# A change to a kernel

A Trainium2 kernel in Tile. Each change is traced through the code before it is run; then its result is given, and at the end why.

## The inputs

From the reference program:

~~~python
kernel_name = 'mk_seq_preln_d1_jaxref_r4_86b858'
def setup_inputs(seed: int=0):
    np.random.seed(seed)
    _w = jnp.asarray
    def _L0_attn_setup():
        import math
        import jax, jax.numpy as jnp
        import numpy as np
        N_EMBD = 256
        N_HEAD = 16
        HEAD_DIM = N_EMBD // N_HEAD
        def alibi_slopes(n_heads):
            start = 2.0 ** (-2.0 ** (-(math.log2(n_heads) - 3)))
            return np.array([start * start ** i for i in range(n_heads)], dtype=np.float32)
        key = jax.random.key(seed)
        k1, k2, k3 = jax.random.split(key, 3)
        B, T, C = (2, 512, N_EMBD)
        x = jax.random.normal(k1, (B, T, C), dtype=jnp.float32)
        w_attn = jax.random.normal(k2, (3 * C, C), dtype=jnp.float32) * (1.0 / math.sqrt(C))
        w_proj = jax.random.normal(k3, (C, C), dtype=jnp.float32) * (1.0 / math.sqrt(C))
        return {'x': x, 'w_attn': w_attn, 'w_proj': w_proj}
    _L0_attn_in = _L0_attn_setup()
    def _L0_ffn_setup():
        import jax, jax.numpy as jnp
        import numpy as np
        H = 16
        E = 8
        EPS = 1e-05
        def _layernorm(x, g, b):
            mu = jnp.mean(x, axis=-1, keepdims=True)
            var = jnp.mean(jnp.square(x - mu), axis=-1, keepdims=True)
            return (x - mu) * jax.lax.rsqrt(var + EPS) * g + b
        key = jax.random.key(seed)
        T, B, C = (256, 8, 256)
        ks = jax.random.split(key, 12)
        s = 0.02
        return {'x': jax.random.normal(ks[0], (T, B, C), jnp.float32), 'in_proj_w': jax.random.normal(ks[1], (3 * C, C), jnp.float32) * s, 'in_proj_b': jnp.zeros((3 * C,), jnp.float32), 'out_w': jax.random.normal(ks[2], (C, C), jnp.float32) * s, 'out_b': jnp.zeros((C,), jnp.float32), 'ln1_g': jnp.ones((C,), jnp.float32), 'ln1_b': jnp.zeros((C,), jnp.float32), 'router_w': jax.random.normal(ks[3], (E, C), jnp.float32) * s, 'router_b': jnp.zeros((E,), jnp.float32), 'w1': jax.random.normal(ks[4], (E, C, C), jnp.float32) * s, 'b1': jnp.zeros((E, C), jnp.float32), 'w2': jax.random.normal(ks[5], (E, C, C), jnp.float32) * s, 'b2': jnp.zeros((E, C), jnp.float32), 'ln2_g': jnp.ones((C,), jnp.float32), 'ln2_b': jnp.zeros((C,), jnp.float32)}
    _L0_ffn_in = _L0_ffn_setup()
    _d = {'L0_attn_x': _L0_attn_in['x'], 'L0_attn_w_attn': _L0_attn_in['w_attn'], 'L0_attn_w_proj': _L0_attn_in['w_proj'], 'L0_ffn_in_proj_w': _L0_ffn_in['in_proj_w'], 'L0_ffn_in_proj_b': _L0_ffn_in['in_proj_b'], 'L0_ffn_out_w': _L0_ffn_in['out_w'], 'L0_ffn_out_b': _L0_ffn_in['out_b'], 'L0_ffn_ln1_g': _L0_ffn_in['ln1_g'], 'L0_ffn_ln1_b': _L0_ffn_in['ln1_b'], 'L0_ffn_router_w': _L0_ffn_in['router_w'], 'L0_ffn_router_b': _L0_ffn_in['router_b'], 'L0_ffn_w1': _L0_ffn_in['w1'], 'L0_ffn_b1': _L0_ffn_in['b1'], 'L0_ffn_w2': _L0_ffn_in['w2'], 'L0_ffn_b2': _L0_ffn_in['b2'], 'L0_ffn_ln2_g': _L0_ffn_in['ln2_g'], 'L0_ffn_ln2_b': _L0_ffn_in['ln2_b']}
    _x0 = _d['L0_attn_x']
    _d['L0_attn_x'] = jax.random.normal(jax.random.fold_in(jax.random.key(seed), 1), (4, 1024, 256), dtype=_x0.dtype)
    del _x0
    return _d
~~~

## The kernel

This version passes the check below. Parts that the changes do not touch are left out, as marked.

~~~python
import math
from contextlib import ExitStack
import concourse.bass as bass
import concourse.tile as tile
from concourse import mybir
from concourse._compat import with_exitstack
F32 = mybir.dt.float32
BF16 = mybir.dt.bfloat16
I32 = mybir.dt.int32
AF = mybir.ActivationFunctionType
ALU = mybir.AluOpType
AX = mybir.AxisListType
PSUM = bass.MemoryType.PSUM
P = 128
B, T, C = 4, 1024, 256
H, D, E = 16, 16, 8
S = 32
G = H // 4
NT = T // P
CC = C // P
QC = 512
EPS = 1e-5
W = 256
PC = W // P
NC = T // W
# ... lines 26 to 28 left out
N_COLUMNS = NT * B
# ... lines 30 to 45 left out
KQ_BUFS = 2
# ... lines 47 to 49 left out
SUMS_BY, INVERTED_BY, Y_BY, DIVIDED_BY, PROJECTED_BY = 7.0, 14.0, 18.0, 29.0, 31.0
EXP_ZERO = -126 * math.log(2.0)
IDENT, MASK_Q, MASK_K, K_ROWS, SLOPES, Q_ROW, IOTA, EARLIER = (
    0, P, 2 * P, 3 * P, 3 * P + T, 3 * P + T + G, 3 * P + T + G + 1, 3 * P + T + G + 1 + E,
# ... lines 54 to 58 left out
def general_layer(ctx: ExitStack, tc: tile.TileContext, x, wq, wk, wv, wp, w_in, w_out, w_r,
# ... lines 60 to 65 left out
    xs = [keep.tile([P, NT, C], F32, tag=f"x{b}", name=f"x{b}") for b in range(B)]
    x_in = lambda b: x[b].rearrange("(n p) c -> p n c", p=P)
    half = NT // 2
# ... lines 69 to 77 left out
    wq_sb = load("wq", wq, [P, CC, G * P], nc.scalar, pad)
    wk_sb = load("wk", wk, [P, CC, G * P], nc.scalar, pad)
# ... lines 80 to 82 left out
    wp_sb = load("wp", wp, [P, CC, C], into=pad)
# ... lines 84 to 99 left out
    def row(at, n=C):
        return row_sb[:, at:at + n]
    def normalised(dst, src, n, name):
        stats = small.tile([P, NT, 6], F32, tag="stats", name=f"stats_{name}")
        mv = small.tile([P, NT, 2], F32, tag="mv", name=f"mv_{name}")
        rstd = small.tile([P, NT], F32, tag="rstd", name=f"rstd_{name}")
# ... lines 106 to 122 left out
    with first as part:
# ... lines 124 to 130 left out
        for n in range(2):
            v = pad.tile([P, NT, H, S], F32, tag=f"v{n}", name=f"v{n}")
            nc.gpsimd.memset(v, 0.0)
            nc.gpsimd.memset(v[:, :, :, D:D + 1], 1.0)
            values.append(v)
            m = pad.tile([P, NT, P], F32, tag=f"low{n}", name=f"low{n}")
            nc.gpsimd.memset(m, 0.0)
            lowest.append(m)
        turned, ready = {}, {}
        def prepare(b):
# ... lines 141 to 153 left out
            for i in range(NT):
# ... lines 155 to 166 left out
        def largest(b, g):
# ... lines 168 to 191 left out
            part_low = small.tile([P, 2, NT, 4], F32, tag="part_low", name=f"low_{name}")
            nc.gpsimd.memset(part_low[:, 1, :half], 3e38)
            for i in range(NT):
# ... lines 195 to 230 left out
        def attend(b, g, ys):
# ... lines 232 to 234 left out
            for c in range(T // QC):
# ... lines 236 to 245 left out
                for kb in range(n_k):
                    own = kb >= half * c
                    off = (kb - half * c) * P if own else 0
                    for pair in range(2):
# ... lines 250 to 262 left out
                        waiting.append((kb, off, pair, pt))
# ... lines 264 to 268 left out
                yt = act.tile([P, QC], F32, tag="yt", name=f"yt_{name}")
                nc.scalar.copy(yt, pv)
                pm = ps_m.tile([P, 4, 4, S], F32, tag="m", name=f"yp_{name}")
                for i in range(4):
                    nc.tensor.transpose(
                        pm[:, i].rearrange("p j s -> p (j s)"), yt[:, i * P:(i + 1) * P], ident
# ... lines 275 to 286 left out
        def project(b, ys):
            for c in range(T // QC):
                yc = act.tile([P, CC, QC], F32, tag="yc", name=f"yc_{b}_{c}", bufs=1)
                flipped(yc, ys[c], ps_m, "m", f"ycp_{b}_{c}", nc.vector.tensor_copy)
                for i in range(half):
                    pm = ps_m.tile([P, QC], F32, tag="m", name=f"op_{b}_{c}")
                    for cc in range(CC):
                        nc.tensor.matmul(
                            pm[:, :C], yc[:, cc, i * P:(i + 1) * P], wp_sb[:, cc],
                            start=cc == 0, stop=cc == CC - 1,
                        )
                    at = xs[b][:, c * half + i]
                    nc.vector.tensor_tensor(at, at, pm[:, :C], ALU.add)
# ... lines 300 to 309 left out
        for b in range(B):
# ... lines 311 to 314 left out
            for g in range(G):
                nxt = ahead(b + (g + 1) // G, (g + 1) % G)
# ... lines 317 to 319 left out
            project(b, ys)
    with ExitStack() as part:
        wts = part.enter_context(pool("wts", 1))
        act = part.enter_context(pool("fact", 2))
# ... lines 324 to 335 left out
        state = [dict() for _ in range(NT)]
        def front(i):
# ... lines 338 to 417 left out
            before = act.tile([P, B, E, E], F32, tag="before", name=f"before_{i}", bufs=1)
# ... lines 419 to 447 left out
        def experts(i):
# ... lines 449 to 451 left out
            for e in range(E):
# ... lines 453 to 468 left out
                st["he"].append(he)
# ... lines 470 to 494 left out
        for _ in front(0):
            pass
        for i in range(NT):
            nxt = front(i + 1) if i + 1 < NT else iter(())
# ... lines 499 to 522 left out
def fast_layer(ctx: ExitStack, tc: tile.TileContext, odd, x, wq, wk, wv, wp, w_in, w_out, w_r,
               w1, b1, w2, b2, rows, consts, pick, out):
    halves = {}
    def span(ap):
        row = ap.ap[0][0]
        lo = ap.offset % row if row else ap.offset
        return ap.tensor.name, lo, lo + sum((n - 1) * step for step, n in list(ap.ap)[1:])
    def told(ins, operands):
        spans = [span(ap) for ap in operands]
        mine = [(seen, lo // QC) for name, lo, _ in spans for seen in [halves.get(name)] if seen]
        spans = [s for s in spans if s[0] not in halves]
        for seen, half in mine:
            for other, theirs in seen[1 - half]:
                if other.engine != ins.ins.engine and not any(
                    a == b and lo <= up and down <= hi
                    for a, lo, hi in spans for b, down, up in theirs
                ):
                    tc.declare_no_dep(ins.ins, other, reason="another bank of the pair")
            seen[half].append((ins.ins, spans))
    nc = Core(tc.nc, told)
    pool = lambda name, bufs, **k: tc.tile_pool(name=name, bufs=bufs, **k)
    keep = ctx.enter_context(pool("keep", 1))
    small = ctx.enter_context(pool("small", 4))
    dram = ctx.enter_context(pool("dram", 1, space=bass.MemoryType.DRAM))
    xpool = ctx.enter_context(pool("xpool", X_BUFS))
    fact = ctx.enter_context(pool("fact", 1))
    ends = ctx.enter_context(pool("ends", 1))
    ctx.enter_context(tc.manual_schedule())
    attention = ExitStack()
    pad = attention.enter_context(pool("pad", 1))
    act = attention.enter_context(pool("act", 1))
    probs = attention.enter_context(pool("probs", N_PROBS))
    ps_s = attention.enter_context(pool("ps_s", 1, space=PSUM))
    def const(name, shape, dtype=F32, into=keep):
        return into.tile(shape, dtype, tag=name, name=name)
    def load(name, src, shape, engine=nc.sync, into=keep):
        t = const(name, shape, into=into)
        engine.dma_start(t, src)
        return t
    half_of, n_pairs, taken = [], [0], []
    tail_banks = []
    def pair_of_banks(name):
        half_of.clear()
        n_pairs[0] += 1
        taken.append(n_pairs[0] % 4)
        return ps_s.tile([P, 2, QC], F32, tag=f"s{n_pairs[0] % 4}", name=name)
    def bank(name):
        if tail_banks:
            return tail_banks[0].tile([P, QC], F32, tag="m", name=name)
        if half_of:
            return half_of.pop()
        pair = pair_of_banks(name)
        halves[pair.tensor.name] = [], []
        half_of.append(pair[:, 1])
        return pair[:, 0]
    batches = [(c, b) for c in range(NC) for b in range(B)]
# ... lines 579 to 584 stand in the diff
        t = xpool.tile([P, PC, C], F32, tag="x", name=f"x_{c}_{b}")
        nc.sync.dma_start(
            t, x[b].rearrange("(n p) c -> p n c", p=P)[:, PC * c:PC * (c + 1)]
        )
        xs[c, b] = t
    low_con = load("low_con", consts[:, SLOPES:], [P, N_CONST - SLOPES], nc.scalar)
    con = lambda at, n=1: low_con[:, at - SLOPES:at - SLOPES + n]
    load_x(0)
    ident = load("ident", consts[:, IDENT:IDENT + P], [P, P], nc.scalar)
    slotted = fact.tile([P, 2, CC, G * P], F32, tag="qkv", name="slotted")
    nc.sync.dma_start(slotted[:, 0], wq)
    nc.scalar.dma_start(slotted[:, 1], wk)
    wv_sb = load("wv", wv, [P, CC, C], into=pad)
    load_x(1)
    load_x(2)
    q_by = const("q_by", [P, G])
    nc.vector.memset(q_by, 0.0)
    for j in range(4):
        r = j * S + D
        nc.scalar.dma_start(q_by[r + 1:r + 2], consts[r:r + 1, SLOPES:SLOPES + G])
    mask = fact.tile([P, P], F32, tag="sc", name="mask")
    nc.scalar.dma_start(mask, consts[:, MASK_Q:MASK_Q + P])
    wp_sb = load("wp", wp, [P, CC, C], into=ends)
    w_in_sb = const("w_in", [P, CC, 3 * C + E])
    nc.sync.dma_start(w_in_sb[:, :, :3 * C], w_in)
    w_out_sb = const("w_out", [P, CC, C + E])
    nc.sync.dma_start(w_out_sb[:, :, :C], w_out)
    w_r_sb = load("w_r", w_r, [P, CC, E])
    columns = const("columns", [P, 4, CC])
    for k, at in enumerate((G1, B1, B_OUT, B_IN + 2 * C)):
        nc.sync.dma_start(columns[:, k], rows[at:at + C].rearrange("(c p) -> p c", p=P))
    row_sb = load("rows", rows[G1:].partition_broadcast(P), [P, N_ROWS - G1])
    def row(at, n=C):
        return row_sb[:, at - G1:at - G1 + n]
    def wide(a):
        return a.unsqueeze(1).to_broadcast([P, B] + list(a.shape)[1:])
    minus_half = const("minus_half", [P, 1])
    nc.vector.memset(minus_half, -0.5)
    at_row = con(Q_ROW)
    number_i = const("number_i", [P, 1], I32)
    nc.gpsimd.iota(number_i, pattern=[[0, 1]], base=0, channel_multiplier=1)
    pos = fact.tile([P, T], F32, tag="pr", name="pos", bufs=2)
    nc.gpsimd.iota(
        pos, pattern=[[1, T]], base=-T // 2, channel_multiplier=0,
        allow_small_or_imprecise_dtypes=True,
    )
    q_pos = const("q_pos", [P, W], into=pad)
    nc.gpsimd.tensor_copy(q_pos, pos[:, :W])
    values = [const(f"v{n}", [P, NT, VS], into=pad) for n in range(2)]
    own_e_i = const("own_e_i", [P, 1], I32)
    nc.vector.tensor_single_scalar(own_e_i, number_i, E - 1, op=ALU.bitwise_and)
    nc.vector.tensor_single_scalar(number_i, number_i, S - 1, op=ALU.bitwise_and)
    number = const("number", [P, 1])
    nc.vector.tensor_copy(number, number_i)
    own_e = const("own_e", [P, 1])
# ... lines 640 to 642 left out
    at_block = const("at_block", [P, NT])
    steep = const("steep", [P, NT])
    for i in range(NT):
# ... lines 646 to 648 left out
    k_by = const("k_by", [P, G])
    nc.vector.tensor_scalar(other, at_row, 4.0, None, ALU.mult)
    nc.vector.tensor_scalar(k_by, con(SLOPES, G), other, None, ALU.mult)
    nc.vector.tensor_scalar(other, at_row, -1.0, 1.0, ALU.mult, ALU.add)
    slots = [const(f"slots{g}", [P, W + T], into=pad) for g in range(G)]
    def key_rows(g, lo, hi, engine):
        engine.tensor_scalar(
            slots[g][:, W + lo:W + hi], pos[:, lo:hi], k_by[:, g:g + 1], is_one, ALU.mult, ALU.add
        )
        if g == 0:
            for i in range(lo // P, hi // P):
                late = slots[g][:, W + i * P + P // 2:W + (i + 1) * P]
                engine.tensor_scalar(late, late, at_block[:, i:i + 1], None, ALU.add)
    def query_rows(c, g):
        qt = slots[g][:, :W]
        nc.vector.tensor_scalar(qt, q_pos, float(c * W), other, ALU.add, ALU.mult)
        nc.vector.tensor_scalar(qt, qt, at_row, q_by[:, g:g + 1], ALU.add, ALU.mult)
        if g == 0:
            for n in range(PC):
                early = qt[:, n * P:n * P + P // 2]
                i = PC * c + n
# ... lines 670 to 676 left out
        stats, mv, _ = tiles
# ... lines 678 to 680 left out
        _, mv, rstd = tiles
# ... lines 682 to 707 left out
    k_of = [dram.tile([C, W + T], F32, tag=f"k_{b}", name=f"k_{b}") for b in range(B)]
    v_of = [dram.tile([P, NT, VS], F32, tag=f"v_{b}", name=f"v_{b}") for b in range(B)]
    y_of, r_of = (
        [
            dram.tile(shape + [size * P], F32, tag=f"{name}_{u}", name=f"{name}_{u}")
            for u, (n, i, size) in enumerate(units)
        ]
        for name, shape in (("y", [G, P]), ("r", [H]))
    )
    all_sums = const("sums", [P, B * NT * H])
    sums, at = [], 0
    for n, i, size in units:
        sums.append(all_sums[:, at:at + size * H])
        at += size * H
    wqk = const("wqk", [P, 2, CC, C], into=pad)
    held = {}
    def x_norm(n, stage):
        c, b = batches[n]
        src = lambda i: xs[c, b][:, i]
        if stage == 0:
            held["norm", n] = norm_stats(src, PC, f"x_{n}", "_x")
        elif stage == 1:
            norm_root(held["norm", n][1], PC)
        else:
            xn = act.tile([P, PC, C], F32, tag="xn", name=f"xn_{n}")
            norm_apply(lambda i: xn[:, i], src, PC, *held.pop(("norm", n)), f"x_{n}")
            held["xn", n] = xn
    def turn(n):
        xn = held.pop(("xn", n))
        xt = act.tile([P, CC, W], F32, tag="xt", name=f"xt_{n}", bufs=2)
        pm = bank(f"xtp_{n}")
        for cc in range(CC):
            for i in range(PC):
                nc.tensor.transpose(
                    pm[:, cc * W + i * P:cc * W + (i + 1) * P],
# ... lines 743 to 745 left out
        held["xt", n] = xt
    def project_qk(n, half):
        c, b = batches[n]
        xt = held["xt", n]
        pm = bank(f"qkp_{n}_{half}")
        for k in range(2):
            for cc in range(CC):
                nc.tensor.matmul(
                    pm[:, k * W:(k + 1) * W], wqk[:, k, cc, half * P:(half + 1) * P],
                    xt[:, cc], start=cc == 0, stop=cc == CC - 1,
                )
        kq = act.tile([P, 2, W], F32, tag=f"kq{half}", name=f"kq_{n}_{half}", bufs=KQ_BUFS)
        nc.vector.tensor_copy(kq.rearrange("p k w -> p (k w)"), pm)
        rows_ = slice(half * P, (half + 1) * P)
        if c == 0:
            held["kq", n, half] = kq
            nc.sync.dma_start(k_of[b][rows_, :2 * W], kq.rearrange("p k w -> p (k w)"))
        else:
            own = k_of[b][rows_, :W]
            both = bass.AP(own.tensor, own.offset, [own.ap[0], ((c + 1) * W, 2), (1, W)])
            nc.sync.dma_start(both, kq)
    def value(n):
        c, b = batches[n]
        xt, vt = held.pop(("xt", n)), values[b % 2]
        pm = bank(f"vp_{n}")
        for i in range(PC):
# ... lines 772 to 776 left out
        own = vt[:, PC * c:PC * (c + 1)]
        nc.scalar.copy(
            own[:, :, 0:H * VD].rearrange("p n (h d) -> p n h d", d=VD)[:, :, :, 0:D],
            pm.rearrange("p (n h d) -> p n h d", n=PC, d=D),
        )
        (nc.sync if c else nc.scalar).dma_start(v_of[b][:, PC * c:PC * (c + 1)], own)
    def load_values(u):
        n, i, _ = units[u]
        c, b = batches[n]
        known = NT if i else PC * c
        if known:
            nc.sync.dma_start(values[b % 2][:, :known], v_of[b][:, :known])
    def fill_slots(u, g):
        n, i, _ = units[u]
        c, b = batches[n]
        if b == 0 and c and i == 0:
            query_rows(c, g)
        for j in range(4):
            at, row_ = slice(j * S, j * S + D), (4 * g + j) * D
            n_cols = W + (c + 1) * W
            src = k_of[b][row_:row_ + D, :n_cols]
            if c == 0:
                row_ = (4 * (g % 2) + j) * D
                src = held["kq", n, g // 2][row_:row_ + D].rearrange("p k w -> p (k w)")
            queue = nc.scalar if u == 0 and j % 2 else nc.sync
            queue.dma_start(slots[g][at, :n_cols], src)
    def blocks_of(u, r):
        n, i, size = units[u]
        first = batches[n][0] * PC + i
        some = QC // (size * P)
        return [
            (kb, max(0, kb - first) * P)
            for kb in range(some * r, min(some * (r + 1), first + size))
        ]
    def n_rounds(u):
        n, i, size = units[u]
        return -(-(batches[n][0] * PC + i + size) // (QC // (size * P)))
    def score(u, g, r):
        n, i, size = units[u]
        name = f"{u}_{g}_{r}"
        kt = slots[g][:, W:]
        qt = slots[g][:, i * P:(i + size) * P]
# ... lines 819 to 821 left out
        for kb, off in blocks_of(u, r):
            to = width + size * P - off
# ... lines 824 to 831 left out
        for pair in range(2):
# ... lines 833 to 836 left out
            pts.append(pt)
        if own:
            for pt in pts:
                blocks = pt.rearrange("p j (n q) -> p j n q", q=W)[:, :, :, 0:P]
                if size == 1:
                    blocks = pt[:, :, width - P:width].unsqueeze(2)
                nc.gpsimd.affine_select(
                    blocks, blocks, pattern=[[0, 2], [0, size], [1, P]],
# ... lines 845 to 847 left out
    def weigh(rounds_):
        parts = []
        for u, g, r, pts in rounds_:
            if not parts or parts[-1][0] != (u, g):
                parts.append(((u, g), []))
            parts[-1][1].append((r, pts))
        pm = pair_of_banks("pv_{}_{}_{}".format(*rounds_[0][:3]))[:, 0]
        for k, ((u, g), of_part) in enumerate(parts):
            n, i, size = units[u]
            c, b = batches[n]
            vt = values[b % 2]
            pv = pm[:, k * W:k * W + size * P]
# ... lines 860 to 863 left out
            for m, (kb, off, pts, first) in enumerate(blocks):
                at_p = 0 if first else at_p
                to = at_p + size * P - off
# ... lines 867 to 874 left out
        for k, ((u, g), of_part) in enumerate(parts):
            n, i, size = units[u]
            c = batches[n][0]
            pv = pm[:, k * W:k * W + size * P]
            if of_part[0][0] == 0 and g % 2 == 0:
                held["yt", g // 2] = ends.tile(
                    [P, 2, W], F32, tag="yt", name=f"yt_{u}_{g}", bufs=2
                )
            yt = held["yt", g // 2][:, :, :size * P]
            if of_part[0][0] == 0:
                nc.scalar.copy(yt[:, g % 2], pv)
            else:
                nc.vector.tensor_tensor(yt[:, g % 2], yt[:, g % 2], pv, ALU.add)
            if g % 2 and of_part[-1][0] == n_rounds(u) - 1:
                (nc.sync if c else nc.scalar).dma_start(
                    y_of[u][g - 1:g + 1].rearrange("g p w -> p g w"), yt
# ... lines 891 to 893 left out
    def load_sums(u):
        part_of_row = units[u][2] * H
        nc.sync.dma_start(
            sums[u], heads_of(u)[:, D].rearrange("h (k w) -> h k w", w=part_of_row)
        )
    def invert(u):
        width = units[u][2] * H
        inverse = small.tile([P, H * W // P], F32, tag="inverse", name=f"inverse_{u}", bufs=2)
        nc.vector.reciprocal(inverse[:, :width], sums[u])
        nc.sync.dma_start(
            r_of[u].rearrange("h (k w) -> (h k) w", w=width), inverse[:, :width]
        )
    def load_y(u):
        width = units[u][2] * P
        yc, su = (
            ends.tile([P, CC, W], F32, tag=tag, name=f"{tag}_{u}", bufs=2)[:, :, :width]
            for tag in ("yc", "su")
        )
        some = P // D
        for cc in range(CC):
            at = slice(some * cc, some * (cc + 1))
            nc.sync.dma_start(
                su[:, cc], r_of[u][at].unsqueeze(1).to_broadcast([some, D, width])
            )
            nc.sync.dma_start(yc[:, cc], heads_of(u)[at, :D])
        held["y", u] = yc, su
    def divide(u):
        yc, su = held["y", u]
        nc.vector.tensor_tensor(yc, yc, su, ALU.mult)
    def add_attended(u, pm):
        n, i, size = units[u]
        at = xs[batches[n]][:, i:i + size].rearrange("p n c -> p (n c)")
        nc.vector.tensor_tensor(at, at, pm[:, :size * C], ALU.add)
    def project(u):
        yc, _ = held.pop(("y", u))
        pm = bank(f"op_{u}")
        for i in range(units[u][2]):
            for cc in range(CC):
                nc.tensor.matmul(
                    pm[:, i * C:(i + 1) * C], yc[:, cc, i * P:(i + 1) * P], wp_sb[:, cc],
                    start=cc == 0, stop=cc == CC - 1,
                )
        add_attended(u, pm)
    slot_sum = const("slot_sum", [P, P])
    nc.gpsimd.memset(slot_sum, 0.0)
    for j in range(4):
        at = slice(j * S, (j + 1) * S)
        nc.gpsimd.tensor_copy(slot_sum[at, at], at_row[at].to_broadcast([S, S]))
    def load_slotted():
        held["wp"] = []
        for pair in range(G // 2):
            w = xpool.tile([P, 2, C], F32, tag="x", name=f"wp_slots{pair}")
            nc.gpsimd.memset(w, 0.0)
            for j in range(4):
                nc.sync.dma_start(
                    w[j * S:j * S + D],
# ... lines 950 to 971 stand in the diff
        if dtype is I32:
            return n
        t = const(name, shape, dtype, into)
        nc.vector.tensor_copy(t, n)
        return t
    lower = const("lower", [P, P], BF16)
    ones_bf = const("ones_bf", [P, P], BF16)
    one_e = const("one_e", [P, E])
    b_bf = [const(f"b{k}_bf", [P, C], BF16) for k in (1, 2)]
    in_bf = const("in_bf", [P, C], BF16)
    out_bf = const("out_bf", [P, C + E], BF16)
    given = [const(f"given{n}", [P, 2 * C]) for n in range(EARLY)]
    row_no = numbered("row_no", [P, 1], [[0, 1]], up=1)
    places = numbered("places", [P, P], [[1, P]])
    def prepare():
        nc.vector.tensor_scalar(lower, mask, -1.0, None, ALU.is_lt)
        nc.vector.memset(ones_bf, 1.0)
        nc.vector.memset(one_e, 1.0)
        for t in b_bf + [in_bf, out_bf]:
            nc.vector.memset(t, 0.0)
        for t in given:
            nc.gpsimd.memset(t, 0.0)
    class Routing:
        def __init__(self):
            self.placed = 0
        def prepare(self):
            self.so_far = const("so_far", [P, E], BF16)
            nc.vector.memset(self.so_far, 0.0)
            self.rows_of = dram.tile([N_COLUMNS * P, 2 * C], F32, tag="rows", name="rows")
            self.numbers = numbered("numbers", [P, N_TILES], [[1, N_TILES]])
            self.firsts = numbered("firsts", [P, len(FIRST) * B], [[P, len(FIRST) * B]])
            self.row_of = numbered("row_of", [P, N_COLUMNS], [[1, N_COLUMNS]])
            self.expert, self.rank = (
                const(name, [P, NT, B]) for name in ("expert", "rank")
            )
            self.by_128, self.left, self.tile_of, self.late = (
                const(name, [P, N_COLUMNS]) for name in ("by_128", "left", "tile_of", "late")
            )
            self.own = const("own", [P, N_COLUMNS, E])
            self.at_place = const("at_place", [P, len(FIRST) * B, P], BF16)
        def split(self, lo, hi):
            flat = self.rank.rearrange("p k t -> p (k t)")[:, lo:hi]
            whole = keep.tile([P, hi - lo], I32, tag="whole", name=f"whole{lo}")
            nc.vector.tensor_copy(whole, flat)
            nc.vector.tensor_single_scalar(whole, whole, 7, op=ALU.logical_shift_right)
            by = self.by_128[:, lo:hi]
            nc.vector.tensor_copy(by, whole)
            nc.vector.scalar_tensor_tensor(
                self.left[:, lo:hi], by, -float(P), flat, ALU.mult, ALU.add
            )
        def spread_first(self, lo, hi):
            self.split(lo, hi)
            self.spread(self.at_place[:, lo:hi], lo, hi)
        def spread(self, at_place, lo, hi):
# ... lines 1026 to 1037 left out
        def count_first(self):
            pm = bank("counts")
# ... lines 1040 to 1051 left out
        def count_all(self, hot):
            self.all = bank("counts_all")[:, :E]
# ... lines 1054 to 1148 left out
        def tabulate(self, n, first, end, tile_of, whose):
# ... lines 1150 to 1177 left out
            if n == 0:
                who = table("who_f", [P, 3, n_tiles])
                yield "D", 1.2
                pm = bank("who_first")[:, :3 * n_tiles].rearrange("p (a n) -> p a n", n=n_tiles)
# ... lines 1182 to 1187 left out
            else:
                at_place, n_first = late["at_place"], len(FIRST) * B
                self.spread(at_place[:, B:], N_COLUMNS - B, N_COLUMNS)
                pm = bank("who")[:, :3 * n_tiles].rearrange("p (a n) -> p a n", n=n_tiles)
# ... lines 1192 to 1230 left out
            tiles_to_do.extend(Tile(t, j) for j in range(n_tiles))
            tables.append(t)
# ... lines 1233 to 1238 left out
    def prepare_biases(stage):
        if stage == 0:
            b1_rows = fact.tile([E, C], F32, tag="equal", name="b1_rows")
# ... lines 1242 to 1245 left out
            b2_rows = fact.tile([E, C], F32, tag="before", name="b2_rows")
            nc.scalar.dma_start(b2_rows, b2)
            b_row = fact.tile([1, 2 * C], F32, tag="u", name="b_row", bufs=2)
# ... lines 1249 to 1252 left out
            held["biases"] = (
# ... lines 1254 to 1257 left out
        src, three = held["biases"][stage - 1]
# ... lines 1259 to 1261 left out
        rest = fact.tile([n, width], F32, tag="pr", name="rest", bufs=2)
        nc.vector.tensor_copy(rest, src)
        pieces = fact.tile([n, 3, width], BF16, tag="turned", name="pieces", bufs=TURNED)
# ... lines 1265 to 1270 left out
    def prepare_router(stage):
        gain, shift, b_out, b_v = (columns[:, k].unsqueeze(2) for k in range(4))
        if stage == 0:
# ... lines 1274 to 1278 left out
            router["turned"] = fact.tile([P, CC, C], F32, tag="ctx", name="turned_w")
            pm = bank("turned_w")
# ... lines 1281 to 1287 left out
            flat = router["flat"] = fact.tile(
# ... lines 1289 to 1295 left out
        if stage == 2:
            pm = bank("passed")
# ... lines 1298 to 1302 left out
            passed = fact.tile([P, C + E], F32, tag="ctx", name="passed")
# ... lines 1304 to 1310 left out
        pm = bank("router")
# ... lines 1312 to 1332 left out
    def front(i, fact, more, last):
        xi = [xs[i // PC, t] for t in range(B)]
        at_x = lambda t: xi[t][:, i % PC]
# ... lines 1336 to 1341 left out
        u_ = fact.tile([P, B, C + E], F32, tag="u", name=f"u_{i}", bufs=1 + more)
# ... lines 1343 to 1347 left out
        def flipped(src, name):
            dst = fact.tile(
                [P, CC, QC], F32, tag="turned", name=f"{name}_{i}", bufs=TURNED if more else 2
            )
            for cc in range(CC):
                pt = bank(f"{name}p_{i}_{cc}")
# ... lines 1354 to 1367 left out
        left_x[i // PC] += 1
        yield "DQ" if more else "D", 2.8
        qkv = fact.tile([P, B, 3 * C + E], F32, tag="qkv", name=f"qkv_{i}")
        def projected_qkv(t, lo, hi):
            pq = bank(f"qkvp_{i}_{t}")[:, :hi - lo]
# ... lines 1373 to 1396 left out
        sc = fact.tile([P, B, B, H], F32, tag="sc", name=f"sc_{i}")
        for t in range(B):
# ... lines 1399 to 1401 left out
            pr = fact.tile([P, B, C], F32, tag="pr", name=f"pr_{i}_{t}", bufs=2)
# ... lines 1403 to 1421 left out
        def weighted(t):
            pr = fact.tile([P, B, C], F32, tag="pr", name=f"pv_{i}_{t}", bufs=2)
# ... lines 1424 to 1430 left out
        if last:
            ct = fact.tile(
                [P, CC, QC], F32, tag="turned", name=f"ct_{i}", bufs=TURNED if more else 2
            )
            def turned_sum(t, pr):
                pt = bank(f"ctp_{i}_{t}")[:, :C].rearrange("p (c q) -> p c q", q=P)
# ... lines 1437 to 1452 left out
        else:
            ctx_ = fact.tile([P, B, C], F32, tag="ctx", name=f"ctx_{i}")
# ... lines 1455 to 1459 left out
        if more:
            held.pop(("qkv",))
        if not last:
            if i < PC * (NC - 2):
# ... lines 1464 to 1468 left out
        for t in range(B):
            pm = bank(f"ao_{i}_{t}")[:, :C + E]
# ... lines 1471 to 1492 left out
        yield "P", 1.0 if i >= NT - 2 else 2.3
        norm_apply(
            lambda t: u[:, t], lambda t: u[:, t], B, mv, rstd, f"h_{i}", scalar=i >= NT - 2
# ... lines 1496 to 1507 left out
        before = fact.tile([P, B, E, E], F32, tag="before", name=f"before_{i}")
        equal = fact.tile([P, B, E, E], F32, tag="equal", name=f"equal_{i}")
# ... lines 1510 to 1535 left out
        pm = bank(f"place_{i}")
# ... lines 1537 to 1562 left out
    class Tile:
# ... lines 1564 to 1601 left out
        def stages(self):
# ... lines 1603 to 1632 left out
            if late["n_oe"] % 2 == 0:
                if late["wide"] and late["n_oe"] % 4:
                    late["oe"] = bank(f"oe_{name}").rearrange("p (k c) -> p k c", c=C)
# ... lines 1636 to 1648 left out
    def finish_tiles(two):
# ... lines 1650 to 1661 left out
        for k, t in enumerate(two):
# ... lines 1663 to 1669 left out
            os.append(o)
# ... lines 1671 to 1683 left out
    class Experts:
# ... lines 1685 to 1688 left out
        def fetch(self):
            self.step += 1
            if tiles_to_do and self.n_fetched - self.n_finished < len(given):
# ... lines 1692 to 1697 left out
                self.fetched.append((t, self.step))
        def finish(self):
# ... lines 1700 to 1705 left out
            if len(self.done) >= n:
                two, self.done = self.done[:n], self.done[n:]
                self.finishing.append((len(two), finish_tiles(two)))
# ... lines 1709 to 1714 left out
        def advance(self, finish=True):
# ... lines 1716 to 1725 left out
            for it in last + self.under_way[::-1]:
                t, stages = it
                if next(stages, self) is self:
                    self.under_way.remove(it)
                    self.done.append(t)
# ... lines 1731 to 1740 left out
    queue, running = [], []
    to_load, left_x = [], [0] * NC
    def load_next():
        while to_load and (
            to_load[0] < X_BUFS or left_x[(to_load[0] - X_BUFS) // B] == PC
# ... lines 1746 to 1765 left out
    def start_fronts():
        while queue and len(running) < 2:
            running.append(Running(queue.pop(0)))
# ... lines 1769 to 1776 left out
                    continue
                on = {"E": "DVE", "P": "DVE", "N": "ACT"}.get(kind)
                if it.ready > max(now, time[on] if on else 0.0) + EARLY_BY:
                    continue
                if on == "DVE" and time["DVE"] > now + AHEAD:
                    continue
                if kind == "R":
                    it.ready = max(now, it.ready) + ROOT
                else:
                    it.ready = busy(on, it.cost if on == "DVE" else 0.5, it.ready)
                left = True
                it.next()
                if it.kind == "end":
                    running.remove(it)
    def take_D(cost):
        for it in list(running):
            while it.kind[0] in "Dd":
                if it.kind == "DQ" and ("qkv",) in held:
                    break
                if it.kind != "d" and it.ready > time["PE"] + EARLY_BY:
                    break
                if cost and cost + it.cost > D_SLOT:
                    break
                if it.kind == "DQ":
                    held["qkv",] = True
                cost += it.cost
                end = product(it.cost, it.next)
                it.ready = max(end + READ, time["DVE"])
            if it.kind == "end":
                running.remove(it)
    begins = [0]
    for u in range(len(units)):
        begins.append(begins[-1] + G * n_rounds(u) // 2)
    of_E, of_D = {}, {}
    def at_E(k, what, cost=0.0):
        of_E.setdefault(k, []).append((cost, what))
    def at_D(k, cost, what):
        of_D.setdefault(k, []).append((cost, what))
    def slots_of(n, half):
        return lambda: [fill_slots(n, 2 * half + k) for k in range(2)]
    for u, (n, i, size) in enumerate(units):
        c, b = batches[n]
        q = begins[u - 1] if u else -2
        e = begins[u + 1]
        if u == n:
            if n > 2:
                at_E(2 * begins[n - 3], lambda n=n: to_load.append(n))
            for k in range(3):
                at_E(2 * q - 7 + k, lambda n=n, k=k: x_norm(n, k), (1.0, 0.0, 0.8)[k])
            at_D(q - 2, 0.9, lambda n=n: turn(n))
            at_D(q - (n == 0), 1.7, lambda n=n: project_qk(n, 0))
            at_D(q + (n > 0), 1.7, lambda n=n: project_qk(n, 1))
            at_D(q + 2, 1.7, lambda n=n: value(n))
        if u > 1:
            at_E(2 * q + 1, lambda u=u: load_values(u))
# ... lines 1832 to 1838 stand in the diff
            (DIVIDED_BY, divide, 0.5),
# ... lines 1840 to 1859 stand in the diff
            query_rows(0, g)
    def clear_values(v):
        nc.gpsimd.memset(v, 0.0)
        nc.gpsimd.memset(
            v[:, :, 0:H * VD].rearrange("p n (h d) -> p n h d", d=VD)[:, :, :, D:VD], 1.0
        )
    def compact_weights():
        for k, copy in enumerate((nc.scalar.copy, nc.gpsimd.tensor_copy)):
            copy(
                wqk[:, k].rearrange("p c (h d) -> p (c h) d", d=D),
                slotted[:, k].rearrange("p c (h s) -> p (c h) s", s=S)[:, :, :D],
            )
    for k in range(2):
        at_E(-7 + 3 * k, lambda k=k: clear_values(values[k]))
    at_E(-9, compact_weights)
    at_E(-8, more_rows)
    for g in range(G):
        at_E(-8, lambda g=g: key_rows(g, 0, W, nc.vector if g else nc.gpsimd))
        at_E(1 + g, lambda g=g: key_rows(g, W, T, nc.vector if g else nc.gpsimd))
    at_E(-5, lambda: [fill_slots(0, g) for g in range(2)])
    at_E(-3, lambda: [fill_slots(0, g) for g in range(2, G)])
    at_E(4, prepare)
    at_E(6, part.prepare)
    for k, at in enumerate((-6, 12, 13, 14, 23)):
        at_E(at, lambda k=k: prepare_biases(k))
    at_D(9, 1.0, lambda: prepare_router(0))
    at_D(10, 1.5, lambda: prepare_router(1))
    at_D(11, 1.2, lambda: prepare_router(2))
    fetching = [True]
    def E_slot(k, some=True):
        for cost, what in of_E.pop(k, []) + pop_due(due_E, time["PE"]):
            what()
            busy("DVE", cost)
        load_next()
        if tables and fetching:
            experts.fetch()
        take_E(some)
    def D_slot(p):
        todo = of_D.pop(p, []) + pop_due(due_D, time["PE"])
        for cost, what in todo:
            product(cost, what)
        take_D(sum(cost for cost, _ in todo))
    for p in range(-6, 0):
        E_slot(2 * p)
        D_slot(p)
        E_slot(2 * p + 1)
    rounds = [
        (u, g, r) for u in range(len(units)) for g in range(G) for r in range(n_rounds(u))
    ]
    waiting, to_fill = [], []
    def columns_of(u, r):
        return sum(units[u][2] * P - off for _, off in blocks_of(u, r))
    def score_next(k):
        u, g, r = rounds[k]
        taken.clear()
        waiting.append((u, g, r, score(u, g, r)))
        end, n = on_tensor(SWITCH + columns_of(u, r) * COLUMN), columns_of(u, r)
        for pair in list(taken):
            pair_free[pair] = busy("ACT", EXP_AT_ALL + 2 * n * EXP, end)
        if r == n_rounds(u) - 1 and u < last_unit:
            to_fill.append((u + 1, g))
    def weigh_next(some):
        taken.clear()
        weigh(some)
        end = on_tensor(SWITCH + sum(columns_of(u, r) for u, _, r, _ in some) * COLUMN)
        read_at(busy("ACT", 0.4, end))
        u, g, r, _ = some[-1]
        if g == G - 1 and r == n_rounds(u) - 1:
            attended(u, time["ACT"])
    def fill():
        while to_fill:
            fill_slots(*to_fill.pop(0))
    for p in range(len(rounds) // 2):
        then = p < len(rounds) // 2 - 1
        score_next(2 * p)
        E_slot(2 * p)
        D_slot(p)
        fill()
        take_E(then)
        score_next(2 * p + 1)
        if len(waiting) > 2:
            weigh_next(waiting[:2])
            del waiting[:2]
        fill()
        E_slot(2 * p + 1, then)
    weigh_next(waiting)
    attention.close()
    half_of.clear()
    tail_banks.append(ctx.enter_context(pool("ps_m", 3, space=PSUM)))
    assert not of_E and not of_D, (sorted(of_E), sorted(of_D))
    for _, what in pop_due(due_E + [], 1e9) + pop_due(due_D + [], 1e9):
        what()
# ... lines 1952 to 1960 stand in the diff
    w1_sb, w2_sb = (const(name, [P, E - 1, CC, C], into=tail) for name in ("w1", "w2"))
    def load_layer(sb, src):
        for lo, hi in ((1, 3), (3, 5), (5, E)):
            nc.sync.dma_start(sb[:, lo - 1:hi - 1], src[:, lo:hi])
    late.update(
        tail=tail, work=work, ps=ps_x, wide=False, n_oe=0, n_out=0, n_hid=0,
        w1=w1_sb.rearrange("p e c f -> p (e c f)"), w2=w2_sb.rearrange("p e c f -> p (e c f)"),
    )
    for k in range(EARLY, N_GIVEN):
        if k < EARLY + X_BUFS - B - G // 2:
            given.append(xpool.tile([P, 2 * C], F32, tag="x", name=f"given{k}"))
        else:
            given.append(const(f"given{k}", [P, 2 * C], into=tail))
    for _ in range(N_OWN):
        experts.fetch()
    fetching.clear()
    load_layer(w1_sb, w1)
    running += [Running(it) for it in queue]
    queue.clear()
    good = ends.tile([P, B * NT * H], F32, tag="yc", name="good", bufs=2)
    n_good = small.tile([P, 1], F32, tag="n_good", name="n_good")
    n_bad = small.tile([P, 1], BF16, tag="n_bad", name="n_bad")
    def check_sums():
        nc.vector.tensor_scalar(good, all_sums, LEAST, None, ALU.is_ge)
        nc.vector.scalar_tensor_tensor(good, all_sums, MOST, good, ALU.is_le, ALU.mult)
        nc.vector.tensor_reduce(n_good, good, AX.X, ALU.add)
        nc.vector.tensor_scalar(
            n_bad, n_good, -1.0, float(B * NT * H), ALU.mult, ALU.add
        )
    of_late = [(LOAD_W2, lambda: load_layer(w2_sb, w2))]
    late["at_place"] = ends.tile([P, 2 * B, P], BF16, tag="su", name="at_places", bufs=2)
    def prepare_rest():
        yield "E", 1.0
        part.prepare_rest(0)
        yield "EC", 2.2
        part.prepare_rest(1)
    threads = [Running(front(NT - 1, fact, 1, True))] + running + [Running(prepare_rest())]
    free = {"PE": 8.0, "DVE": 6.0, "ACT": 2.0, "POOL": 6.0}
    threads[0].ready = 9.0
    engine_of = {"E": "DVE", "P": "DVE", "A": "ACT", "N": "ACT", "R": "POOL", "D": "PE", "d": "PE"}
    def begin(it):
        if it.kind == "DQ" and ("qkv",) in held or it.kind[1:] == "C" and part.placed < NT - 1:
            return 1e9
        return max(it.ready, free[engine_of[it.kind[0]]])
    def take(it, at):
        on, kind, end = engine_of[it.kind[0]], it.kind, at + it.cost
        if kind == "DQ":
            held["qkv",] = True
        free[on] = end
        for cost in it.more:
            free["PE"] = max(free["PE"], at) + cost
        it.next()
        it.ready = end + LAG
        if on == "PE" and it.kind != "d":
            it.ready = end + COPIED
# ... lines 2016 to 2020 left out
        at = tile_begin()
# ... lines 2022 to 2027 left out
        for at, what in list(of_late):
# ... lines 2029 to 2031 left out
        at, _, it = min((begin(it) + FIRST_BY * n, n, it) for n, it in enumerate(threads))
# ... lines 2033 to 2038 left out
    for _ in range(HELD_BACK // 2):
        tile_step(False)
    for _ in part.tabulate_rest():
# ... lines 2042 to 2044 left out
    for _ in range(2):
        experts.fetch()
    n = 0
    while experts.left():
# ... lines 2049 to 2052 left out
        if n == 11:
            pm = bank("n_badp")
# ... lines 2055 to 2068 left out
def _constants():
# ... lines 2070 to 2082 left out
    con[p % S == D + 1, SLOPES:SLOPES + G] = 1.0
# ... lines 2084 to 2088 left out
def kernel(**inputs):
# ... lines 2090 to 2101 left out
    arrays = {
# ... lines 2103 to 2106 left out
        "wp": turned(a["L0_attn_w_proj"]),
# ... lines 2108 to 2123 left out
    args = [
        nc.dram_tensor(k, v.shape, mybir.dt.from_np(v.dtype), kind="ExternalInput").ap()
        for k, v in arrays.items()
    ]
    args.append(nc.dram_tensor("out_0_dram", (B, T, C), F32, kind="ExternalOutput").ap())
# ... lines 2129 to 2132 left out
~~~

## The check

Each version is built for the chip and then run in the instruction-level simulator with its race detector on. The run must end, and the outputs must be finite and agree with the reference within bounds. A version can fail by a data race, a semaphore race, a deadlock, NaN or inf, wrong values, a read of memory that it has not written, or a refusal by the build. The simulator fills memory that was never written with NaN and refuses most reads of bytes that still belong to an earlier tile. Tile gives a tile its slot at its first write; tiles of one tag take their slots in the order in which the code first writes them, while other ready work may be reordered; a deadlock over slots is found when the kernel is built. The race detector takes semaphore waits and drains, with what follows from them, as order. Queue order serves between TensorE's matmuls and transposes, except in the row-tile case below; on another engine it does not order a compute instruction's write after an earlier compute instruction's read, whatever the distance. It also counts as data races, when nothing orders them, two engines on one PSUM bank and 32-partition quadrant, reads included; two matmuls from different row tiles of one tiling mode into one bank and quadrant; and two Pool instructions in which different Q7 cores both read or both write the same 16 partitions, the cores being counted from each operand's start partition. A wait on an engine's compute instruction covers its earlier compute instructions. Most reads of SBUF or PSUM bytes last written under another tensor's name are refused, padding included.

## Change 1, to the kernel above

~~~diff
--- before.py
+++ after.py
@@ -579,6 +579,7 @@
     units = [(n, 0, PC if n < (NC - 1) * B else 1) for n in range(NC * B)]
     units += [(n, i, 1) for i in range(1, PC) for n in range((NC - 1) * B, NC * B)]
     last_unit = len(units) - 1
+    on_chip = ((NC * B - 1), last_unit - 1, last_unit)
     xs = {}
     def load_x(n):
         c, b = batches[n]
@@ -950,22 +951,26 @@
                     wp[:, pair].rearrange("(g j d) c -> j d g c", g=2, d=D)[j],
                 )
             held["wp"].append(w)
-    def normalise(g):
+    def normalise(u, g):
         if g % 2 == 0:
-            held["yn", g // 2] = ends.tile([P, 2, W], F32, tag="su", name=f"yn_{g}", bufs=2)
-        yt, yn = (held[k, g // 2][:, g % 2, :P] for k in ("yt", "yn"))
-        pm = bank(f"sum_{g}")[:, :P]
+            held["yn", u, g // 2] = (
+                ends.tile([P, 2, W], F32, tag="yc" if g else "su", name=f"yn_{u}_{g}", bufs=2)
+                if u == last_unit else
+                act.tile([P, 2, W], F32, tag=f"kq{g // 2}", name=f"yn_{u}_{g}", bufs=KQ_BUFS)
+            )
+        yt, yn = (held[k][:, g % 2, :P] for k in (("yt", g // 2), ("yn", u, g // 2)))
+        pm = bank(f"sum_{u}_{g}")[:, :P]
         nc.tensor.matmul(pm, slot_sum, yt, start=True, stop=True)
         nc.vector.reciprocal(yn, pm)
         nc.vector.tensor_tensor(yn, yn, yt, ALU.mult)
-    def project_slots():
-        pm = bank(f"op_{last_unit}")
+    def project_slots(u):
+        pm = bank(f"op_{u}")
         for g in range(G):
             nc.tensor.matmul(
-                pm[:, :C], held["yn", g // 2][:, g % 2, :P], held["wp"][g // 2][:, g % 2],
+                pm[:, :C], held["yn", u, g // 2][:, g % 2, :P], held["wp"][g // 2][:, g % 2],
                 start=g == 0, stop=g == G - 1,
             )
-        add_attended(last_unit, pm)
+        add_attended(u, pm)
     def numbered(name, shape, pattern, up=0, base=0, dtype=F32, into=keep):
         n = const(name + "_i", shape, I32, into)
         nc.gpsimd.iota(n, pattern=pattern, base=base, channel_multiplier=up)
@@ -1832,7 +1837,9 @@
     due_E, due_D = [], []
     def attended(u, at):
         size = units[u][2]
-        if u == last_unit:
+        if u in on_chip:
+            if u < last_unit:
+                due_E.append((at + SUMS_BY, 0.0, lambda: load_sums(u)))
             return
         for by, what, cost in (
             (SUMS_BY, load_sums, 0.0), (INVERTED_BY, invert, 0.3), (Y_BY, load_y, 0.0),
@@ -1840,20 +1847,26 @@
         ):
             due_E.append((at + by, cost, lambda what=what: what(u)))
         due_D.append((at + PROJECTED_BY, 0.9 * size, lambda: projected(u)))
+    n_projected = [0] * NT
     def projected(u):
         n, i, size = units[u]
-        c, b = batches[n]
-        project(u)
-        if b == B - 1:
-            queue.extend(front(PC * c + i + k, fact, 1, False) for k in range(size))
+        c = batches[n][0]
+        (project_slots if u in on_chip else project)(u)
+        for k in range(PC * c + i, PC * c + i + size):
+            n_projected[k] += 1
+            if n_projected[k] == B:
+                queue.append(front(k, fact, 1, False))
     def pop_due(due, now):
         some = sorted((it for it in due if it[0] <= now), key=lambda it: it[0])
         for it in some:
             due.remove(it)
         return [(cost, what) for _, cost, what in some]
-    at_E(2 * begins[last_unit] + 1, load_slotted)
-    for g in range(2):
-        at_D(begins[last_unit] + 2 + g, 0.5, lambda g=g: normalise(g))
+    at_E(2 * begins[on_chip[0] - 1], load_slotted)
+    for u in on_chip:
+        for g in range(2 if u == last_unit else G):
+            at_D(begins[u] + 2 + g, 0.5, lambda u=u, g=g: normalise(u, g))
+        if u < last_unit:
+            at_D(begins[u] + 2 + G, 1.8, lambda u=u: projected(u))
     def more_rows():
         nc.vector.tensor_scalar(q_by, q_by, -4.0, at_row, ALU.mult, ALU.add)
         for g in range(G):
@@ -1952,9 +1965,9 @@
     for it in running:
         it.ready = 0.0
     for g in range(2, G):
-        normalise(g)
+        normalise(last_unit, g)
     load_sums(last_unit)
-    project_slots()
+    project_slots(last_unit)
     tail = ctx.enter_context(pool("tail", 1))
     work = ctx.enter_context(pool("work", 2))
     ps_x = ctx.enter_context(pool("ps_x", 1, space=PSUM))
~~~

### Trace

1. The hunks.
- Hunk 1 adds `on_chip`. `units` has 16 + 4 entries, so `last_unit` = 19 and `on_chip` = (15, 18, 19).
- Hunk 2: `normalise(u, g)` keys `yn` by unit. Unit 19 uses pool `ends`, tags `su` and `yc`. Units 15 and 18 use pool `act`, tags `kq0`, `kq1`, `bufs=KQ_BUFS`. `project_slots(u)` takes a unit.
- Hunk 3: `attended` returns early for 15, 18 and 19, and schedules only `load_sums` for 15 and 18.
- Hunk 4: `n_projected` starts a front after B projections. `load_slotted` moves to E slot `2 * begins[14]`. New D-slot calls of `normalise` and `projected`.
- Hunk 5: the tail calls pass `last_unit`.

2. Units and `begins`. Units 0–11 have size 2, so `some` = 2 and rounds = 1, 2, 3 for c = 0, 1, 2. Units 12–15 are (n, 0, 1) with ceil(7/4) = 2 rounds. Units 16–19 are (12..15, 1, 1) with ceil(8/4) = 2 rounds. The increments of `begins` are 2, 4, 6, 4, 4, giving `begins[4]` = 8, `[8]` = 24, `[12]` = 48, `[14]` = 56, `[15]` = 60, `[18]` = 72, `[19]` = 76, `[20]` = 80. All three on-chip units have size 1, which matches `:P` and `pm[:, :size * C]`.

3. Is `yt` complete and still the same tile when `normalise` reads it? Pair p = begins[u] + g scores both rounds of group g. `weigh_next(waiting[:2])` fires once `waiting` exceeds 2, so the rounds of pair p are weighed at the end of pair p+1. For unit 15, g0 is weighed at the end of 61 and normalised in `D_slot(62)`; g1 at 62 and 63; g2 at 63 and 64; g3 at 64 and 65. `held["yt", 0]` is replaced by unit 16's g0 at the end of 65, after its last use at 63. `held["yt", 1]` is replaced at the end of 67, after 65. Every read finds its own unit's tile, both rounds added.

4. Are all slots popped? Unit 18 normalises at 74–77 and projects at 78; unit 19 normalises at 78 and 79; unit 15 projects at 66. The loop runs p = 0..79, so `assert not of_E and not of_D` holds. E slot 112 is `E_slot(2 * 56)`.

5. Tags `kq0` and `kq1`, 2 slots each, shape [P, 2, W] as before. The last `project_qk` (n = 15) is at D slots q = 56 and 57, and those tiles are released after their DMA to `k_of`. `yn_15` is first written at 62 and 64 and last read at 66. `yn_18` is written at 74 and 76 and read at 78, before `attention.close()`. No slot is wanted while both are held.

6. Tags `su` and `yc` for unit 19. `yn_19_0` takes an `su` slot at 78 and `yn_19_2` a `yc` slot in the tail. The other users are `load_y` of units 16 and 17, possibly still pending. Each is released by its own `divide` and `project`. Those are traced in the flush of `due_D`, before `normalise(19, 2)`. If `load_y(17)` came after 78 while `su_16` was undivided, that could be a cycle, had `divide(16)` to wait for something queued behind that load. `DIVIDED_BY` for unit 16 is 29 after pair 69, and `Y_BY` for unit 17 is 18 after pair 73. Four pairs of two rounds probably take more than 11 time units, so `divide(16)` would come first. The cost constants are left out, so this stays likely rather than shown.

7. `load_sums` for 15 and 18 stays in `due_E` and is flushed at worst after the loop, so `all_sums` is fully written for `check_sums`. Its source `y_of[u]` is still written by the DMA in `weigh`. `r_of[15]` and `r_of[18]` lose both their writer and their reader.

8. Fronts. Block 6 needs units 12–15, so its count reaches 4 after the last of them. Block 7 gets 16, 17, 18 through `projected`. Unit 19 calls `project_slots` directly, so the count stops at 3 and `front(NT - 1, ...)` is started once, in `threads`. Blocks 0–5 reach 4 on the fourth projection, as before.

9. Values. `slot_sum` has `at_row` broadcast in each 32-row diagonal block, so each row receives its slot's sum row. `w` is zeroed by `memset` outside rows `j*S:j*S+D`. Reciprocal and multiply take one PSUM input, then two SBUF inputs from partition 0, which is legal on VectorE. Each matmul group in `project_slots` opens with `start=g == 0` in its own `bank`.

10. Tag `x` under the moved `load_slotted`. It takes two `xpool` tiles of tag `x`, now held from E slot 112 (pair 56) to the tail. Before the change they were taken at E slot 153. From n = `X_BUFS` on, `load_next` admits load n only when `left_x[(n - X_BUFS) // B] == PC`, and this count ignores the two `wp` tiles. Load 15 enters `to_load` at E slot 96 and must be traced before `x_norm(15, 0)` at E slot 105. All x loads therefore precede the `wp` tiles in code order, and the `wp` tiles are allocations 17 and 18 of the tag.

11. Are two slots free at pair 56? `X_BUFS` is left out. The tail line `k < EARLY + X_BUFS - B - G // 2` suggests `X_BUFS` ≥ 6. Tiles of c = 3 (four of them) stay live. The tiles of chunk c are released only when fronts 2c and 2c+1 have read them. At pair 56 the c = 2 tiles are live: unit 11 is weighed at the end of 48, projected 31 time units later, and fronts 4 and 5 follow. That makes 8 live tiles, plus 2 for `wp`.
- Load 15 by E slot 105 needs `left_x[(15 - X_BUFS) // 4] == 2`. Fronts 4 and 5 cannot have run by pair 52, so the index is at most 1 and `X_BUFS` ≥ 8.
- With `X_BUFS` ≥ 10 and chunk 1 left, the two slots exist.
- With 8 or 9, the Pool `memset(w, 0.0)` waits for a c = 2 release. That release needs fronts 4 and 5, traced later. Under `tc.manual_schedule()` the Pool queue would block the `affine_select` calls behind it, and a cycle would form.
- With 12 or more, load 15 needs only chunk 0 left. Chunk 1 must then have been released by pair 56 or spare slots must exist. Unit 7 ends at pair 24 and its fronts start about 31 time units later, well before pair 56.

The deciding constant is unseen, so no failure follows from the printed lines.

12. Weighing. No certain fault appears in data, banks, shapes or asserts. The possible faults are both slot cycles found at build: tag `x` if `X_BUFS` is below 10, and less likely `su`. The riskiest new access is the read of `yt` by `normalise(15, g)`, closed by `at_D(begins[u] + 2 + g, ...)` landing one pair after the matching `weigh_next`. The forecast is a pass, with deadlock as the main alternative.

Verdict before the run: it passes the check (chance of passing: 62 in 100).

### Result

The version passed the check. It also gave the right result on a Trainium2 chip.

## Why change 1 passed

A near version read memory that it had not written, or went out of bounds:

~~~text
RuntimeError: Attempt to read data for sbuf tensor yn_19_0_7660 (id: 809) accessed memory that's potentially conflicting with
  - su_16_7061 (line 910, id: 763)
~~~

From that version to this one:

~~~diff
--- before.py
+++ after.py
@@ -954,10 +954,10 @@
     def normalise(u, g):
         if g % 2 == 0:
-            held["yn", g // 2] = (
+            held["yn", u, g // 2] = (
                 ends.tile([P, 2, W], F32, tag="yc" if g else "su", name=f"yn_{u}_{g}", bufs=2)
                 if u == last_unit else
                 act.tile([P, 2, W], F32, tag=f"kq{g // 2}", name=f"yn_{u}_{g}", bufs=KQ_BUFS)
             )
-        yt, yn = (held[k, g // 2][:, g % 2, :P] for k in ("yt", "yn"))
+        yt, yn = (held[k][:, g % 2, :P] for k in (("yt", g // 2), ("yn", u, g // 2)))
         pm = bank(f"sum_{u}_{g}")[:, :P]
         nc.tensor.matmul(pm, slot_sum, yt, start=True, stop=True)
@@ -968,5 +968,5 @@
         for g in range(G):
             nc.tensor.matmul(
-                pm[:, :C], held["yn", g // 2][:, g % 2, :P], held["wp"][g // 2][:, g % 2],
+                pm[:, :C], held["yn", u, g // 2][:, g % 2, :P], held["wp"][g // 2][:, g % 2],
                 start=g == 0, stop=g == G - 1,
             )
@@ -1867,5 +1867,5 @@
             at_D(begins[u] + 2 + g, 0.5, lambda u=u, g=g: normalise(u, g))
         if u < last_unit:
-            at_D(begins[u] + 3 + G, 1.8, lambda u=u: projected(u))
+            at_D(begins[u] + 2 + G, 1.8, lambda u=u: projected(u))
     def more_rows():
         nc.vector.tensor_scalar(q_by, q_by, -4.0, at_row, ALU.mult, ALU.add)
~~~

The tightest place is D slot 78, where unit 18 ends and unit 19 begins. `begins[18]` = 72 and `begins[19]` = 76, so `projected(18)` sits at 72 + 2 + 4 = 78 and `normalise(19, 0)` at 76 + 2 = 78. Two lines keep the units apart: the key `held["yn", u, g // 2]`, and the slot `begins[u] + 2 + G`, whose call is appended before unit 19's.

The near version had neither. It kept `held["yn", g // 2]` and projected at `begins[u] + 3 + G` = 79. `normalise(19, 0)` at 78 replaced entry 0 with `yn_19_0`, so `project_slots(18)` read unit 19's tile for g = 0 and g = 1. `of_D[79]` held `projected(18)` ahead of `normalise(19, 1)`, so column block `[:, 1, :P]` was still unwritten under that name. The message names `yn_19_0_7660` and `su_16_7061`, the earlier holder of that `su` slot; it does not name the reader, but by the code the first read of that tile outside the block `normalise(19, 0)` wrote is the g = 1 matmul of `project_slots(18)`. The deciding rule is the check's: most reads of SBUF or PSUM bytes last written under another tensor's name are refused, this matmul's among them. For unit 15, slot 67 met no other `normalise`. By the code, either line alone would close this read (not run).

The trace in hindsight. Step 6 miscounts: by the rule of step 3, the last rounds of unit 16 are weighed at the end of pair 68 and those of unit 17 at the end of pair 72, not 69 and 73; the gap of four pairs stands. Step 6 also places `divide` in `due_D`, where the code puts it in `due_E`, and its list of other users of the two tags omits `good` (tag `yc`) and `at_places` (tag `su`) in the tail. Step 3 placed each `normalise` of unit 15 one pair after its `weigh_next`. Step 4 put `projected(18)` and `normalise(19, 0)` both at 78, but never asked which tile `project_slots(18)` reads; the key by unit was only listed in step 1, and step 12 named the `yt` read as riskiest instead. Step 6 rested on left-out cost constants and step 11 on the left-out `X_BUFS`. The result settles both: the build found no slot cycle on `su` or on `x`.

To carry over. When a step written for one unit is extended to several whose schedule slots overlap, list each slot's calls in append order and check which tile every dictionary key holds at the read. A handle not keyed by unit can be replaced by the next unit's tile before its last use.
